# A change to a kernel

A Trainium2 kernel in raw Bass. Each change is traced through the code before it is run; then its result is given, and at the end why.

## The inputs

From the reference program:

~~~python
kernel_name = 'mk_recurrent_d1_jaxref_r4_cfdb0b'
_drawn_inputs = setup_inputs
def setup_inputs(seed: int=0):
    np.random.seed(seed)
    _w = jnp.asarray
    def _L0_attn_setup():
        import jax, jax.numpy as jnp
        import numpy as np
        B, T, D, H = (4, 512, 256, 16)
        HD = D // H
        def l2_norm(x, eps=1e-12):
            return x / jnp.maximum(jnp.linalg.norm(x, axis=-1, keepdims=True), eps)
        key = jax.random.key(seed)
        ks = jax.random.split(key, 11)
        std = 0.02
        w = lambda k, shape: jax.random.normal(k, shape, jnp.float32) * std
        return dict(x=jax.random.normal(ks[0], (B, T, D), jnp.float32), Wq=w(ks[1], (D, D)), Wk=w(ks[2], (D, D)), Wv=w(ks[3], (D, D)), Wgamma=w(ks[4], (D, H)), Wf1=w(ks[5], (D, HD)), Wf2=w(ks[6], (HD, D)), Wog1=w(ks[7], (D, HD)), Wog2=w(ks[8], (HD, D)), norm_w=jnp.ones((D,), jnp.float32), Wo=w(ks[9], (D, D)))
    _L0_attn_in = _L0_attn_setup()
    def _L0_ffn_setup():
        import jax, jax.numpy as jnp
        import numpy as np
        B, S, D = (2, 512, 256)
        E, K, DFF = (8, 2, 4 * 256)
        EPS_GATE = 1e-08
        EPS_LN = 1e-05
        key = jax.random.key(seed)
        ks = jax.random.split(key, 4)
        scaled = lambda k, shape, fan: jax.random.normal(k, shape, jnp.float32) / np.sqrt(fan).astype(np.float32)
        return {'x': jax.random.normal(ks[0], (B, S, D), jnp.float32), 'Wg': scaled(ks[1], (D, E), D), 'bg': jnp.zeros((E,), jnp.float32), 'W1': scaled(ks[2], (E, D, DFF), D), 'b1': jnp.zeros((E, DFF), jnp.float32), 'W2': scaled(ks[3], (E, DFF, D), DFF), 'b2': jnp.zeros((E, D), jnp.float32), 'gamma': jnp.ones((D,), jnp.float32), 'beta': jnp.zeros((D,), jnp.float32)}
    _L0_ffn_in = _L0_ffn_setup()
    _d = {'L0_attn_x': _L0_attn_in['x'], 'L0_attn_Wq': _L0_attn_in['Wq'], 'L0_attn_Wk': _L0_attn_in['Wk'], 'L0_attn_Wv': _L0_attn_in['Wv'], 'L0_attn_Wgamma': _L0_attn_in['Wgamma'], 'L0_attn_Wf1': _L0_attn_in['Wf1'], 'L0_attn_Wf2': _L0_attn_in['Wf2'], 'L0_attn_Wog1': _L0_attn_in['Wog1'], 'L0_attn_Wog2': _L0_attn_in['Wog2'], 'L0_attn_norm_w': _L0_attn_in['norm_w'], 'L0_attn_Wo': _L0_attn_in['Wo'], 'L0_ffn_Wg': _L0_ffn_in['Wg'], 'L0_ffn_bg': _L0_ffn_in['bg'], 'L0_ffn_W1': _L0_ffn_in['W1'], 'L0_ffn_b1': _L0_ffn_in['b1'], 'L0_ffn_W2': _L0_ffn_in['W2'], 'L0_ffn_b2': _L0_ffn_in['b2'], 'L0_ffn_gamma': _L0_ffn_in['gamma'], 'L0_ffn_beta': _L0_ffn_in['beta']}
    _x0 = _d['L0_attn_x']
    _d['L0_attn_x'] = jax.random.normal(jax.random.fold_in(jax.random.key(seed), 1), (8, 512, 256), dtype=_x0.dtype)
    del _x0
    return _d
def setup_inputs(seed=0):
    import zlib
    import numpy as np
    out = dict(_drawn_inputs(seed))
    spreads = {'L0_attn_norm_w': (1.0, 0.2),
     'L0_ffn_bg': (0.0, 0.1),
     'L0_ffn_b1': (0.0, 0.365),
     'L0_ffn_b2': (0.0, 0.1),
     'L0_ffn_gamma': (1.0, 0.2),
     'L0_ffn_beta': (0.0, 0.404)}
    factors = {'L0_attn_Wgamma': 8.0,
     'L0_attn_Wf1': 8.0,
     'L0_attn_Wf2': 8.0,
     'L0_attn_Wog1': 8.0,
     'L0_attn_Wog2': 8.0}
    for name, (base, spread) in spreads.items():
        noise = np.random.default_rng([zlib.crc32(name.encode()), seed]).standard_normal(out[name].shape)
        drawn = base * np.exp(spread * noise) if base else spread * noise
        out[name] = jnp.asarray(drawn.astype(out[name].dtype))
    for name, factor in factors.items():
        out[name] = (out[name] * factor).astype(out[name].dtype)
    return out
~~~

## The kernel

This version passes the check below. Parts that the changes do not touch are left out, as marked.

~~~python
from contextlib import ExitStack
import concourse.bass as bass
from concourse import mybir
F32 = mybir.dt.float32
ALU = mybir.AluOpType
ACT = mybir.ActivationFunctionType
AX = mybir.AxisListType
P = 128
B, T, D = 8, 512, 256
H, HD = 16, 16
E, DFF = 8, 1024
KC = D // P
FC = DFF // P
NT = B * T // P
# ... lines 15 to 17 left out
MT = 256
MH = MT // P
NM = (2 * B * T - E) // MT + E
RING = 16
NP = RING // 2
NCH = T // RING
ROW = HD + 1
CHAIN = 9
EPS = 1e-5
ZR = 3
ZP = P
ZN = NM * MT // (ZP * ZR)
RS = 4
OB = 6
SL = 4
FR = 16
# ... lines 34 to 42 stand in the diff
RB = 3
GATED = 3
SHARED = 7
LAND0, LAND_STEP = 390.0, 15.9
PAIR_STEP = 3.83
def build(nc, x, wq, wk, wv, wgamma, wf1, wf2, wog1, wog2, norm_w, wo,
          wg, bg, w1, b1, w2, b2, gamma, beta, out):
    ctx = ExitStack()
    with ctx:
# ... lines 52 to 55 left out
        def sem(name):
            return ctx.enter_context(nc.semaphore(name))
        rec_d = nc.dram_tensor("rec_d", [NCH, RING, B, H, REC], F32, kind="Internal").ap()
# ... lines 59 to 61 left out
        x_acc = sb("x_acc", [P, NT, XW])
        ident = sb("ident", [P, P])
        tri = sb("tri", [P, P])
        ones = sb("ones", [P, P])
# ... lines 66 to 70 left out
        wo_sb = sb("wo_sb", [P, KC, D])
# ... lines 72 to 81 left out
        stats = sb("stats", [P, NT, 6])
        nmean = sb("nmean", [P, NT])
        var = sb("var", [P, NT])
        rstd = sb("rstd", [P, NT])
        shift = sb("shift", [P, NT])
        lt = sb("lt", [P, 3, 8])
        neghalf = sb("neghalf", [P, NT])
# ... lines 89 to 93 left out
        xTs = [xT2[:, n, :, :] for n in range(2)]
        t1 = [sb(f"t1_{n}", [2 * HD, P]) for n in range(2)]
        work = sb("work", [P, 32 * D])
# ... lines 97 to 129 left out
        gT = sb("gT", [P, 2, KC, 2 * P])
        o4 = YR * 2 * GM * D
        yab = wts[:, 0:o4].rearrange("p (r c g d) -> p r c g d", r=YR, c=2, g=GM)
        yn = wts[:, o4:o4 + 2 * GM * D].rearrange("p (u d) -> p u d", u=2 * GM)
        rbh = sb("rbh", [P, RB, RING, REC])
        state = sb("state", [P, SR, HD, HD])
        prod_a = sb("prod_a", [P, NP, 3, HD, ROW])
# ... lines 137 to 139 left out
        cross = sb("cross", [P, 2, NP, HD])
        pair = sb("pair", [P, 2, NP])
        obh = sb("obh", [P, OB, RING, HD])
        psA = [ps(f"psA{n}", [P, 512]) for n in range(2)]
        psB = [ps(f"psB{n}", [P, 512]) for n in range(2)]
# ... lines 145 to 159 stand in the diff
        s_pool0 = sem("s_pool0")
        s_id = sem("s_id")
        s_st = sem("s_st")
# ... lines 163 to 208 left out
        s_hb = sem("s_hb")
        s_y = sem("s_y")
        s_ys = sem("s_ys")
# ... lines 212 to 218 left out
        s_yl = [sem(f"s_yl{n}") for n in range(YR)]
        s_yab = sem("s_yab")
# ... lines 221 to 223 left out
        s_g2 = sem("s_g2")
        s_rb = [sem(f"s_rb{n}") for n in range(RB)]
# ... lines 226 to 232 left out
        s_og = sem("s_og")
        s_od = [sem(f"s_od{n}") for n in range(OB)]
        s_fl = [sem(f"s_fl{n}") for n in range(SL)]
# ... lines 236 to 244 stand in the diff
        s_sgm = sem("s_sgm")
        s_xl = [sem(f"s_xl{n}") for n in range(SL)]
        s_res = sem("s_res")
        s_out = [sem(f"s_out{n}") for n in range(SL)]
# ... lines 249 to 255 left out
        xs_v = xs_d.rearrange("(t s p) d -> t p s d", s=MH, p=P)
        y_v = y_d[0:2 * NT * P, :].rearrange("(c g n p) d -> c g p n d", c=2, n=GM, p=P)
# ... lines 258 to 269 left out
        def prepared(c):
            return 8 * min(c + 1, SHARED + 1) + (c >= SHARED) + 3 * max(0, c - SHARED)
        def shared(g):
            return g // NP >= SHARED
# ... lines 274 to 279 stand in the diff
            n, u = g % NP, g // NP % RB
            wide = [P, 2, HD, HD]
            rows = rbh[:, u, 2 * n:2 * n + 2, :].rearrange("p j c -> p (j c)")[:, F_:2 * REC - F_ + 2 * A_]
# ... lines 283 to 285 left out
        def read_left(eng, g):
            n, u = (g - 1) % NP, (g - 1) // NP % RB
            eng.tensor_tensor(prod_q[:, g % SR, 0, :, 0:HD], state[:, g % SR, :, :],
                              over_v(rbh[:, u, 2 * n + 1, Q_:Q_ + HD]), ALU.mult).then_inc(s_q, 1)
        def read_found(eng, g):
            n, u = g % NP, g // NP % RB
            eng.tensor_tensor(prod_q[:, g % SR, 1, :, 0:HD], state[:, g % SR, :, :],
                              over_v(rbh[:, u, 2 * n, Q_:Q_ + HD]), ALU.mult).then_inc(s_q, 1)
        def read_both(eng, g):
            n, u = g % NP, g // NP % RB
# ... lines 296 to 300 left out
        def _(sp):
            def load_x(g):
                for n in range(*STATS[g]):
                    sp.dma_start(x_acc[:, n, 0:D], x_v[n]).then_inc(s_x[g], 16)
# ... lines 305 to 309 left out
            for w, lo, hi in ((wv, 0, D), (wgamma, D, D + H), (wg, D + H, D + H + E)):
                sp.dma_start(w_vgg[:, :, lo:hi], w.rearrange("(c p) n -> p c n", p=P)).then_inc(s_w, 16)
# ... lines 312 to 317 left out
            sp.dma_start(wo_sb[:, :, :], wo.rearrange("(c p) n -> p c n", p=P)).then_inc(s_c, 16)
# ... lines 319 to 337 left out
            def next_chunk(c):
                sp.wait_ge(s_og, c + 1)
                sp.wait_ge(s_recd[(c + RB) % RS], 16 * ((c + RB) // RS + 1))
# ... lines 341 to 356 left out
            for u in range(2):
                sp.wait_ge(s_yd[u], 16 * MH * ((NM + 1 - u) // 2))
            def fetch(n):
                sp.wait_ge(s_od[n % OB], 16 * (n // OB + 1))
                if n >= FR:
                    sp.wait_ge(s_oT, n - FR + 1)
                if n >= SL:
                    sp.wait_ge(s_fb, n - SL + 1)
                sp.dma_start(f_on[:, n % FR, :], o_r[n]).then_inc(s_fl[n % SL], 16)
            def fetch_x(n):
                if n >= SL:
                    sp.wait_ge(s_out[n % SL], 16 * (n // SL))
                sp.dma_start(fx[:, n % SL, :], x_v[n]).then_inc(s_xl[n % SL], 16)
            def store(n):
                sp.wait_ge(s_res, n + 1)
# ... lines 372 to 395 stand in the diff
        @block.gpsimd
        def _(pool):
            pool.memset(w_up[:, :], 0.0).then_inc(s_pool0, 1)
            pool.memset(zero[:, :], 0.0).then_inc(s_pool0, 1)
            pool.iota(x_acc[:, :, D + 1], [[P, NT]], base=0, channel_multiplier=1,
# ... lines 401 to 404 left out
            pool.memset(ident[:, :], 0.0).then_inc(s_id, 1)
            pool.memset(tri[:, :], 1.0).then_inc(s_id, 1)
            pool.memset(ones[:, :], 1.0).then_inc(s_id, 1)
            pool.memset(neghalf[:, :], -0.5).then_inc(s_id, 1)
# ... lines 409 to 416 left out
            def scales(g):
                lo, hi = STATS[g]
                pool.wait_ge(s_var, g + 1)
                pool.tensor_tensor(rstd[:, lo:hi], var[:, lo:hi], neghalf[:, lo:hi], ALU.pow).then_inc(s_pr, 1)
                pool.wait_ge(s_pr, g + 1)
                pool.tensor_tensor(shift[:, lo:hi], nmean[:, lo:hi], rstd[:, lo:hi], ALU.mult).then_inc(s_rstd, hi - lo)
            def factors(n, u, first, last):
# ... lines 424 to 432 left out
                pool.tensor_tensor(rinv[:, u, :], ssm[:, u, :], neghalf[:, 0:H], ALU.pow).then_inc(s_ng, 1)
# ... lines 434 to 446 left out
            def scatter(n, c):
                pool.indirect_dma_start(xs_d, bass.IndirectOffsetOnAxis(idx[:, 2 * n + c:2 * n + c + 1], 0),
                                        x_acc[:, n, :], None).then_inc(s_sc, 16)
# ... lines 450 to 452 left out
            pool.tensor_copy(x_acc[:, :, D], gs[:, 4, :]).then_inc(s_idx, 1)
            pool.tensor_scalar(x_acc[:, :, D + 1], x_acc[:, :, D + 1], float(NT * P), None, ALU.add).then_inc(s_idx, 1)
# ... lines 455 to 458 left out
            def number(t):
                v = t % 2
                pool.wait_ge(s_xg[v], 16 * (t // 2 + 1))
                if t >= 2:
                    pool.wait_ge(s_yd[v], 16 * MH * (t // 2))
                pool.tensor_copy(ids[:, v, :], xg[v][:, :, D + 1]).then_inc(s_ids, 1)
            def land(t, q):
                v = t % 2
                pool.wait_ge(s_ids, t + 1)
                if t >= 1:
                    pool.wait_ge(s_yd[1 - v], 16 * MH * ((t + 1) // 2))
                if t >= 2:
                    pool.wait_ge(s_yd[v], 16 * MH * (t // 2))
                pool.wait_ge(s_ys, t * MH + (q + 3))
                pool.indirect_dma_start(y_d, bass.IndirectOffsetOnAxis(ids[:, v, q:q + 1], 0),
                                        ysb[v][:, q, :], None).then_inc(s_yd[v], 16)
            def spreads(j):
                lo, hi = 2 * j, 2 * j + 2
                pool.wait_ge(s_sq, hi)
                pool.tensor_scalar(ysq[:, lo:hi], ysq[:, lo:hi], 1.0 / D, EPS, ALU.mult, ALU.add).then_inc(s_yp, 1)
                pool.wait_ge(s_yp, 2 * j + 1)
                pool.tensor_tensor(yrs[:, lo:hi], ysq[:, lo:hi], neghalf[:, lo:hi], ALU.pow).then_inc(s_yp, 1)
                pool.wait_ge(s_yp, 2 * j + 2)
                pool.wait_ge(s_ynm, j + 1)
                pool.tensor_tensor(ysh[:, lo:hi], ynm[:, lo:hi], yrs[:, lo:hi], ALU.mult).then_inc(s_yr, 1)
            def products(g):
                c, n = g // NP, g % NP
                pool.wait_ge(s_chain, g * CHAIN + 1)
                if n == 0 and c == SHARED:
                    pool.wait_ge(s_prep, prepared(c))
                if n == 0 and c > SHARED:
                    pool.wait_ge(s_pp, 3 * (c - SHARED))
# ... lines 491 to 494 left out
                    read_found(pool, g)
                else:
                    read_both(pool, g)
# ... lines 498 to 506 stand in the diff
                pool.tensor_tensor(fx[:, n % SL, :], fx[:, n % SL, :], f_sg[:, n % SL, :], ALU.add).then_inc(s_res, 1)
            def prepare_part(c, part):
                u, done = c % RB, 3 * (c - SHARED - 1)
                rows = rbh[:, u, :, :].rearrange("p (n j) c -> p n (j c)", j=2)
                wide = [P, NP, 2, HD]
# ... lines 512 to 515 left out
                if part == 0:
                    pool.wait_ge(s_rb[u], c // RB * 16 + 16)
# ... lines 518 to 522 left out
                    pool.wait_ge(s_pp, done + 2)
                    pool.tensor_tensor(fk, fk, both(REC + F_), ALU.mult).then_inc(s_pp, 1)
            number(0)
            landed = 0
# ... lines 527 to 556 stand in the diff
        @block.scalar
        def _(act):
            def normal(n):
                act.wait_ge(s_rstd, n + 1)
                act.activation(x_acc[:, n, 0:D], x_acc[:, n, 0:D], ACT.Identity, bias=shift[:, bass.ds(n, 1)],
                               scale=rstd[:, bass.ds(n, 1)]).then_inc(s_xn, 1)
            def turned(n, u, first):
# ... lines 564 to 567 left out
                act.activation(xTs[u][:, :, :], psT[u][:, 0:D].rearrange("p (c t) -> p c t", c=KC), ACT.Copy)\
# ... lines 569 to 571 left out
            def silus(n, u4, first, last):
# ... lines 573 to 579 left out
                act.activation(t1[u][:, :], psT[u][0:2 * HD, D:D + P], ACT.Copy).then_inc(s_t1, 1)
# ... lines 581 to 585 left out
                act.activation(sg[:, u, :], psA[u][:, :], ACT.Sigmoid).then_inc(s_sg, 1)
# ... lines 587 to 591 left out
                act.activation(gam[:, u, :], psB[u][:, D:D + H], ACT.Sigmoid).then_inc(s_gam, 1)
                act.activation(rec[:, u4, :, V_:V_ + HD], heads(psB[u][:, 0:D]), ACT.Copy).then_inc(s_v, 1)
# ... lines 594 to 609 left out
            act.activation(b1_sb[:, :], psT[0][:, 0:E * FC], ACT.Copy).then_inc(s_b1, 1)
            act.wait_ge(s_c, 16 * N_C)
            act.activation(wo_sb[:, 0, :], wo_sb[:, 0, :], ACT.Copy, scale=nw[:, 0:1]).then_inc(s_hb, 4)
            act.activation(wo_sb[:, 1, :], wo_sb[:, 1, :], ACT.Copy, scale=nw[:, 1:2]).then_inc(s_ys, 2)
# ... lines 614 to 626 left out
            def turn_rows(t, v):
                act.wait_ge(s_xgT, t + 1)
                act.activation(xgT[:, :, :], psT[0][:, :].rearrange("p (c t) -> p c t", c=KC), ACT.Copy).then_inc(s_xgs, 1)
            def expert_tile(t, v, first, last):
                e = act.value_load(etab[0:1, bass.ds(t, 1)], min_val=0, max_val=E - 1)
                for m in range(FC):
                    act.wait_ge(s_h, t * (FC // 2) + (m // 2 + 1))
                    act.activation(hT[:, m, :], psA[m // 2 % 2][:, m % 2 * MT:(m % 2 + 1) * MT], ACT.Gelu,
                                   bias=b1_sb[:, bass.ds(e * FC + m, 1)]).then_inc(s_hb, 1)
# ... lines 636 to 640 left out
                for q in range(MH):
                    act.wait_ge(s_y, t * MH + (q + 1))
                    if not first:
                        act.wait_ge(s_yd[v], (t // 2) * (16 * MH))
                    act.activation(ysb[v][:, q, :], psF[q][:, 0:D], ACT.Copy, scale=xg[v][:, q, D:D + 1]).then_inc(s_ys, 1)
                if last == 0:
                    load_w2(later, v)
                if last == 0:
                    act.wait_ge(s_ys, t * MH + (MH + 2))
# ... lines 650 to 666 left out
            for u in range(2):
                act.wait_ge(s_yd[u], 16 * MH * ((NM + 1 - u) // 2))
            def load_y(g):
                for c in range(2):
                    act.dma_start(yab[:, g % YR, c, :, :], y_v[c, g]).then_inc(s_yl[g % YR], 16)
            def summed(n):
                return sums[n // 2 % 2][:, n % 2 * D:(n % 2 + 1) * D]
            def moments(j):
                lo, hi = 2 * j, 2 * j + 2
                act.wait_ge(s_yab, j + 1)
                for n in range(lo, hi):
                    if j > 0:
                        act.wait_ge(s_sq, n - 1)
                    act.activation(junk[:, n % 2, :], summed(n), ACT.Copy, accum_out=ysum[:, n:n + 1]).then_inc(s_sum, 1)
                act.wait_ge(s_sum, hi)
                act.activation(ynm[:, lo:hi], ysum[:, lo:hi], ACT.Copy, scale=-1.0 / D).then_inc(s_ynm, 1)
                act.wait_ge(s_ynm, j + 1)
                for n in range(lo, hi):
                    act.activation(junk[:, n % 2, :], summed(n), ACT.Square, bias=ynm[:, n:n + 1],
                                   accum_out=ysq[:, n:n + 1]).then_inc(s_sq, 1)
            def normed(j):
                act.wait_ge(s_yr, j + 1)
                for n in range(2 * j, 2 * j + 2):
                    if j >= GM:
                        act.wait_ge(s_yT, j - GM + 1)
                    act.activation(yn[:, n % (2 * GM), :], summed(n), ACT.Identity, bias=ysh[:, n:n + 1],
                                   scale=yrs[:, n:n + 1]).then_inc(s_yn, 1)
            def silu_g(j):
                act.wait_ge(s_yT, j + 1)
                if j >= 2:
                    act.wait_ge(s_gB, j - 1)
                for c in range(KC):
                    act.activation(gT[:, j % 2, c, :], psT[0][:, c * 2 * P:(c + 1) * 2 * P], ACT.Silu,
# ... lines 700 to 736 stand in the diff
                pe.wait_ge(s_xn, n + 1)
                if not first:
                    pe.wait_ge(s_t1, n - 1)
                for c in range(KC):
                    mm = pe.transpose(psT[u][:, c * P:(c + 1) * P], x_acc[:, n, c * P:(c + 1) * P], ident[:, :])
                mm.then_inc(s_T, 1)
            def project(n, u, first, last):
# ... lines 744 to 746 left out
                for c in range(KC):
                    mm = pe.matmul(psT[u][0:2 * HD, D:D + P], w_low[:, c, :], xTs[u][:, c, :],
                                   start=(c == 0), stop=(c == KC - 1))
                mm.then_inc(s_L, 1)
                if not first:
                    pe.wait_ge(s_kq, n - 1)
                for c in range(KC):
                    mm = pe.matmul(psA[u][:, :], xTs[u][:, c, :], w_kq[:, c, :], start=(c == 0), stop=(c == KC - 1))
                mm.then_inc(s_A, 1)
# ... lines 756 to 758 left out
                for c in range(KC):
                    mm = pe.matmul(psB[u][:, 0:D + H + E], xTs[u][:, c, :], w_vgg[:, c, :],
                                   start=(c == 0), stop=(c == KC - 1))
                mm.then_inc(s_Bp, 1)
# ... lines 763 to 772 left out
            pe.transpose(psT[0][:, 0:E * FC], b1_rows[:, :], ident[0:E * FC, 0:E * FC]).then_inc(s_b1t, 1)
            pe.wait_ge(s_kq, NT)
            pe.wait_ge(s_lg, NT)
            pe.wait_ge(s_sel, 1)
# ... lines 777 to 782 stand in the diff
                for c in range(KC):
                    for q in range(MH):
                        mm = pe.transpose(psT[0][:, c * MT + q * P:c * MT + (q + 1) * P],
                                          xg[v][:, q, c * P:(c + 1) * P], ident[:, :])
                mm.then_inc(s_xgT, 1)
            def expert_tile(t, v, nth, last):
# ... lines 789 to 791 left out
                for m in range(FC):
                    if m % 2 == 0:
                        pe.wait_ge(s_hb, t * FC + (m + 2))
                    for c in range(KC):
                        mm = pe.matmul(psA[m // 2 % 2][:, m % 2 * MT:(m % 2 + 1) * MT], w1_sb[v][:, c, m * P:(m + 1) * P],
                                       xgT[:, c, :], start=(c == 0), stop=(c == KC - 1))
                    if m % 2 == 1:
                        mm.then_inc(s_h, 1)
# ... lines 800 to 802 left out
                for q in range(MH):
                    pe.wait_ge(s_ys, t * MH + (q + 1))
                    for m in range(FC):
                        if q == 0:
                            pe.wait_ge(s_hb, t * FC + (m + 5))
                        pe.matmul(psF[q][:, 0:D], hT[:, m, q * P:(q + 1) * P], w2_sb[v][:, m, :],
                                  start=(m == 0), stop=False)
                    pe.matmul(psF[q][:, 0:D], ones[0:1, :], b2_flat[:, bass.ds(e * D, D)], start=False, stop=True)\
                        .then_inc(s_y, 1)
            turn_rows(0, 0, 0)
            with pe.Fori(0, (NM - 1) // 2) as tp:
                for v in range(2):
                    expert_tile(tp * 2 + v, v, tp, False)
            expert_tile(NM - 1, 0, (NM - 1) // 2, True)
            def add_experts(j):
                g = j // 2
                pe.wait_ge(s_yl[g % YR], 32 * (g // YR + 1))
                if j >= 2:
                    pe.wait_ge(s_yn, 2 * (j - 1))
                for n in range(2 * j, 2 * j + 2):
                    for c in range(2):
                        mm = pe.matmul(sums[j % 2][:, n % 2 * D:(n % 2 + 1) * D], ident[:, :], yab[:, g % YR, c, n % GM, :],
                                       start=(c == 0), stop=(c == 1))
# ... lines 826 to 833 stand in the diff
                    for n in range(2 * j, 2 * j + 2):
                        mm = pe.transpose(psT[0][:, (2 * c + n % 2) * P:(2 * c + n % 2 + 1) * P],
                                          yn[:, n % (2 * GM), c * P:(c + 1) * P], ident[:, :])
                mm.then_inc(s_yT, 1)
            def turn_back(j):
                pe.wait_ge(s_gT, KC * (j + 1))
                if j > 0:
                    pe.wait_ge(s_g2, 2 * j)
                for n in range(2):
                    for c in range(KC):
# ... lines 844 to 874 stand in the diff
                st = stats[:, lo:hi, :]
                n = hi - lo
                me, mo, ve, vo = st[:, :, 1], st[:, :, 4], st[:, :, 2], st[:, :, 5]
                dve.tensor_tensor(lt[:, 1, 0:n], me, mo, ALU.subtract).then_inc(count, 1)
                dve.tensor_tensor(lt[:, 0, 0:n], me, mo, ALU.add).then_inc(count, 1)
                dve.tensor_tensor(lt[:, 2, 0:n], ve, vo, ALU.add).then_inc(count, 1)
                dve.wait_ge(count, at + 1)
                dve.scalar_tensor_tensor(out=lt[:, 1, 0:n], in0=lt[:, 1, 0:n], scalar=D / 4.0, in1=lt[:, 1, 0:n],
                                         op0=ALU.mult, op1=ALU.mult).then_inc(count, 1)
                dve.wait_ge(count, at + 2)
                dve.tensor_scalar(nmean[:, lo:hi], lt[:, 0, 0:n], -0.5, None, ALU.mult).then_inc(count, 1)
                dve.wait_ge(count, at + 4)
                dve.tensor_tensor(lt[:, 2, 0:n], lt[:, 2, 0:n], lt[:, 1, 0:n], ALU.add).then_inc(count, 1)
                dve.wait_ge(count, at + 6)
            def in_stats(g):
                lo, hi = STATS[g]
                dve.wait_ge(s_x[g], 16 * (hi - lo))
                for n in range(lo, hi):
                    dve.bn_stats(stats[:, n, :], x_acc[:, n, 0:D]).then_inc(s_st, 1)
                dve.wait_ge(s_st, hi)
                spread(lo, hi, s_stc, 6 * g)
                dve.tensor_scalar(var[:, lo:hi], lt[:, 2, 0:hi - lo], 1.0 / D, EPS, ALU.mult, ALU.add).then_inc(s_var, 1)
# ... lines 897 to 907 left out
            def square_sums(n):
                u = n % 2
                dve.wait_ge(s_v, n + 1)
                dve.tensor_tensor(logits[:, n, :], psB[u][:, D + H:D + H + E], bg_bc[:, :], ALU.add).then_inc(s_lg, 1)
# ... lines 912 to 914 left out
                dve.tensor_reduce(ss[:, u, :], heads(ksq), AX.X, ALU.add).then_inc(s_ss, 1)
# ... lines 916 to 926 left out
            def route():
# ... lines 928 to 940 left out
                dve.tensor_tensor(ex, logits[:, :, :], over_e(0), ALU.subtract).then_inc(s_gt, 1)
# ... lines 942 to 955 left out
                dve.tensor_tensor(sel.rearrange("p (t e) -> p t e", e=E), m1, m2, ALU.add).then_inc(s_sel, 1)
# ... lines 957 to 961 left out
                dve.tensor_tensor(x_acc[:, :, D], gs[:, 2, :], gs[:, 0, :], ALU.mult).then_inc(s_gate1, 1)
# ... lines 963 to 970 left out
                link(dve.tensor_tensor(nte[:, 2, :], nte[:, 1, :], nte[:, 0, :], ALU.subtract))
                link(dve.tensor_scalar(nte[:, 2, :], nte[:, 2, :], float(MT), None, ALU.mult))
                link(dve.tensor_tensor(cum[:, :, :], cum[:, :, :], tot[:, :, :], ALU.subtract))
                link(dve.tensor_tensor(cum[:, :, :], cum[:, :, :], psT[0][:, 0:NT * E].rearrange("p (t e) -> p t e", e=E), ALU.add))
                link(dve.tensor_tensor(cum[:, :, :], cum[:, :, :], nte[:, 2, :].unsqueeze(1).broadcast_to(wide), ALU.add))
                for c, mask in enumerate((m1, m2)):
                    link(dve.tensor_tensor(mask, mask, cum[:, :, :], ALU.mult))
                    link(dve.tensor_reduce(slot[:, :, c], mask, AX.X, ALU.add))
                across = [P, NM, E - 1]
                link(dve.tensor_tensor(cmpt[:, :, :], tidx[:, :].unsqueeze(2).broadcast_to(across),
                                       nte[:, 1, 0:E - 1].unsqueeze(1).broadcast_to(across), ALU.is_ge))
                link(dve.tensor_reduce(etab_f[:, :], cmpt[:, :, :], AX.X, ALU.add))
                dve.tensor_copy(etab[:, :], etab_f[:, :]).then_inc(s_slot, 2)
            def out_stats(n):
                dve.wait_ge(s_fl[n % SL], 16 * (n // SL + 1))
# ... lines 986 to 1000 stand in the diff
                k1, q1 = tok[:, :, 0, K_:K_ + HD], tok[:, :, 0, Q_:Q_ + HD]
                first = prepared(c - 1)
                dve.tensor_tensor(cross[:, 1, :, :], a2, k1, ALU.mult).then_inc(s_prep, 1)
# ... lines 1004 to 1009 left out
                dve.tensor_reduce(pair[:, :, :], cross[:, :, :, :], AX.X, ALU.add).then_inc(s_prep, 1)
                dve.wait_ge(s_prep, first + 6)
                dve.tensor_tensor(f1, f1, f2_, ALU.mult).then_inc(s_prep, 1)
                if c >= SHARED:
                    dve.tensor_copy(home_a, a1).then_inc(s_prep, 1)
                dve.wait_ge(s_prep, prepared(c))
            def prepared_rows(c, u):
                dve.wait_ge(s_pp, 3 * (c - SHARED))
                dve.wait_ge(s_chain, c * NP * CHAIN)
                tok = rbh[:, u, :, :].rearrange("p (n j) c -> p n j c", j=2)
                dve.tensor_copy(prod_a[:, :, 0:3:2, :, HD], tok[:, :, :, V_:V_ + HD]).then_inc(s_prep, 1)
                dve.tensor_copy(home_a, tok[:, :, 0, A_:A_ + HD]).then_inc(s_prep, 1)
                dve.tensor_reduce(pair[:, :, :], cross[:, :, :, :], AX.X, ALU.add).then_inc(s_prep, 1)
# ... lines 1023 to 1025 left out
            def sum_row(g, side):
                row = 2 * g - 1 + side
                c = row // RING
                dve.wait_ge(s_q, min(2 * g + 1, T))
                dve.wait_ge(s_chain, min(g + 1, T // 2) * CHAIN)
                if row % RING == 0 and c >= OB:
                    dve.wait_ge(s_od[c % OB], c // OB * 16)
                dve.tensor_reduce(obh[:, c % OB, row % RING, :], prod_q[:, g % SR, side, :, :], AX.X, ALU.add).then_inc(s_o, 1)
            def two_steps(g, tile=None):
# ... lines 1035 to 1047 left out
                dve.tensor_reduce(ubuf[:, par, :, :], prod_a[:, n, 0:3:2, :, :], AX.X, ALU.add).then_inc(s_chain, 1)
# ... lines 1049 to 1065 left out
                dve.tensor_tensor(decayed, decayed, outer[:, 0, :, :], ALU.add).then_inc(s_chain, 1)
# ... lines 1067 to 1071 left out
                dve.tensor_tensor(new, decayed, outer[:, 1, :, :], ALU.add).then_inc(s_chain, 2)
                if g > 1:
                    sum_row(g - 2, 1)
            def two_shared_steps(g, out_tile=None):
                n, u, par = g % NP, g // NP % RB, g % 2
                old, new = state[:, g % SR, :, :], state[:, (g + 1) % SR, :, :]
                u1, u2, raw = home_u[:, par, 0, :], home_u[:, par, 1, :], ubuf[:, par, 1, :]
                done = g * CHAIN + 1
                dve.wait_ge(s_chain, done)
                dve.tensor_tensor(prod_a[:, n, 0, :, 0:HD], old, over_v(home_a[:, n, :]), ALU.mult).then_inc(s_chain, 1)
                sum_row(g - 2, 0)
                dve.wait_ge(s_chain, done + 1)
                dve.tensor_reduce(u1, prod_a[:, n, 0, :, :], AX.X, ALU.add).then_inc(s_chain, 1)
                sum_row(g - 2, 1)
                dve.wait_ge(s_chain, done + 2)
                dve.tensor_tensor(home_o, over_v(rbh[:, u, 2 * n, K_:K_ + HD]), over_k(u1), ALU.mult).then_inc(s_chain, 1)
                dve.wait_ge(s_dec, g + 1)
                dve.tensor_reduce(raw, prod_a[:, n, 2, :, :], AX.X, ALU.add).then_inc(s_chain, 1)
                dve.tensor_scalar(prod_q[:, g % SR, 1, :, HD], u1, pair[:, 0, n:n + 1], None, ALU.mult).then_inc(s_chain, 1)
                dve.wait_ge(s_chain, done + 4)
                dve.scalar_tensor_tensor(out=u2, in0=u1, scalar=pair[:, 1, n:n + 1], in1=raw, op0=ALU.mult, op1=ALU.add)\
                    .then_inc(s_chain, 1)
                dve.wait_ge(s_chain, done + 3)
                dve.tensor_tensor(home_o, prod_a[:, n, 1, :, 0:HD], home_o, ALU.add).then_inc(s_chain, 1)
# ... lines 1096 to 1112 stand in the diff
                if c <= SHARED:
                    prepare(c, u)
                else:
                    prepared_rows(c, u)
                for n in range(NP):
                    if slots is not None and slots + n == NT + 1:
                        route()
                    if n == GATED and 0 < c <= SHARED:
# ... lines 1121 to 1127 stand in the diff
            in_stats(1)
            dve.wait_ge(s_w, 16 * N_W)
            for n in range(HEAD):
                silu(n)
# ... lines 1132 to 1134 left out
                if n + 1 < HEAD:
                    scale_k(n)
                    scale_a(n)
            for r in range(SR):
                dve.memset(prod_q[:, r, 0, :, HD], 0.0).then_inc(s_pad, 1)
# ... lines 1140 to 1146 stand in the diff
                for side in range(2):
                    sum_row(g, side)
# ... lines 1149 to 1155 stand in the diff
            gated(NT - 1)
_INS = ['L0_attn_x', 'L0_attn_Wq', 'L0_attn_Wk', 'L0_attn_Wv', 'L0_attn_Wgamma', 'L0_attn_Wf1', 'L0_attn_Wf2',
        'L0_attn_Wog1', 'L0_attn_Wog2', 'L0_attn_norm_w', 'L0_attn_Wo', 'L0_ffn_Wg', 'L0_ffn_bg', 'L0_ffn_W1',
        'L0_ffn_b1', 'L0_ffn_W2', 'L0_ffn_b2', 'L0_ffn_gamma', 'L0_ffn_beta']
_OUTS = [((B, T, D), 'float32')]
# ... lines 1161 to 1178 left out
~~~

## The check

Each version is built for the chip and then run in the instruction-level simulator with its race detector on. The run must end, and the outputs must be finite and agree with the reference within bounds. A version can fail by a data race, a semaphore race, a deadlock, NaN or inf, wrong values, a read of memory that it has not written, or a refusal by the build. The simulator fills memory that was never written with NaN and refuses most reads of bytes that still belong to an earlier tile.

## Change 1, to the kernel above

~~~diff
--- before.py
+++ after.py
@@ -34,9 +34,12 @@
 XW = D + 2
 HEAD = 4
 WOVEN = NCH - 4
+FIRST = WOVEN * NP - 3
+OUTS = T // 2 - FIRST
+LATE = OUTS - 2
 LAG = 5
 STATS = ((0, 4), (4, 8), (8, 16), (16, 24), (24, 32))
-NORMS = tuple((q, q + 4) for q in range(0, NT - 4, 4)) + ((NT - 4, NT - 1), (NT - 1, NT))
+NORMS = tuple((q, q + 4) for q in range(0, NT - 4, 4)) + ((NT - 4, NT - 2), (NT - 2, NT - 1), (NT - 1, NT))
 GM = 4
 YR = 3
 SR = 4
@@ -145,15 +148,16 @@
         psF = [ps(f"psF{n}", [P, 512]) for n in range(2)]
         psT = [ps(f"psT{n}", [P, 512]) for n in range(2)]
         sums = [psF[0], psF[1]]
-        home_a = psT[1][:, 0:NP * HD].rearrange("p (n k) -> p n k", n=NP)
         home_u = psB[1][:, 0:4 * HD].rearrange("p (r j v) -> p r j v", r=2, j=2)
         home_o = psB[1][:, 4 * HD:4 * HD + HD * HD].rearrange("p (v k) -> p v k", v=HD)
-        oTs = xTs
+        home_a = psB[1][:, 4 * HD + HD * HD:4 * HD + HD * HD + NP * HD].rearrange("p (n k) -> p n k", n=NP)
         sel = gw[:, 0, :, :].rearrange("p t e -> p (t e)")
         b2_flat = b2_sb[:, :, :].rearrange("a e n -> a (e n)")
         f_on = work[:, 0:FR * D].rearrange("p (u d) -> p u d", u=FR)
         fx, f_sg = (work[:, (FR + n * SL) * D:(FR + (n + 1) * SL) * D].rearrange("p (u d) -> p u d", u=SL)
                     for n in range(2))
+        o5 = (FR + 2 * SL) * D
+        oTs = work[:, o5:o5 + 4 * D].rearrange("p (u h c t) -> p u h c t", u=2, h=2, c=KC)
         s_x = [sem(f"s_x{n}") for n in range(len(STATS))]
         s_w = sem("s_w")
         s_c = sem("s_c")
@@ -236,9 +240,9 @@
         s_fb = sem("s_fb")
         s_fs = sem("s_fs")
         s_fv = sem("s_fv")
-        s_fp = sem("s_fp")
         s_fr = sem("s_fr")
-        s_on = sem("s_on")
+        s_ws = sem("s_ws")
+        s_wc = sem("s_wc")
         s_oT = sem("s_oT")
         s_oTs = sem("s_oTs")
         s_s = sem("s_s")
@@ -274,6 +278,8 @@
         def gate_outputs(eng, c):
             eng.tensor_tensor(obh[:, c % OB, :, :], obh[:, c % OB, :, :], rbh[:, c % RB, :, O_:O_ + HD], ALU.mult)\
                 .then_inc(s_og, 1)
+        def projected(n):
+            return psA[(n + 1) // 2 % 2 if n == NT - 1 else n // 2 % 2][:, n % 2 * D:(n % 2 + 1) * D]
         def over_v(row):
             return row.unsqueeze(1).broadcast_to([P, HD, HD])
         def decay_and_read(eng, g):
@@ -372,24 +378,26 @@
                 sp.dma_start(out_v[n], fx[:, n % SL, :]).then_inc(s_out[n % SL], 16)
             for n in range(2):
                 fetch(n)
-            for s in range((NCH - WOVEN) * NP):
-                if s + 2 < NT - 1:
+            for s in range(OUTS):
+                if s + 2 < NT - 2:
                     fetch(s + 2)
+                if s + 2 == LATE:
+                    fetch(NT - 2)
                 if s >= LAG + 1:
                     store(s - LAG - 1)
-                if s + 2 >= LAG:
+                if LAG <= s + 2 < NT + LAG:
                     fetch_x(s + 2 - LAG)
-                if s % NP == GATED:
-                    c = WOVEN + s // NP - 1
+                if (FIRST + s) % NP == GATED:
+                    c = (FIRST + s) // NP - 1
                     sp.wait_ge(s_og, c + 1)
                     if c + RB < NCH:
                         load_chunk(c + RB, c % RB)
                     store_chunk(c)
             store_chunk(NCH - 1)
             fetch(NT - 1)
-            for n in range((NCH - WOVEN) * NP - LAG - 1, NT):
+            for n in range(OUTS - LAG - 1, NT):
                 store(n)
-                if n + 3 < NT:
+                if OUTS + 2 - LAG <= n + 3 < NT:
                     fetch_x(n + 3)
             for u in range(SL):
                 sp.wait_ge(s_out[u], 16 * (NT // SL))
@@ -498,9 +506,7 @@
             def out_scales(q):
                 lo, hi = NORMS[q]
                 pool.wait_ge(s_fv, q + 1)
-                pool.tensor_tensor(rstd[:, lo:hi], var[:, lo:hi], neghalf[:, lo:hi], ALU.pow).then_inc(s_fp, 1)
-                pool.wait_ge(s_fp, q + 1)
-                pool.tensor_tensor(shift[:, lo:hi], nmean[:, lo:hi], rstd[:, lo:hi], ALU.mult).then_inc(s_fr, hi - lo)
+                pool.tensor_tensor(rstd[:, lo:hi], var[:, lo:hi], neghalf[:, lo:hi], ALU.pow).then_inc(s_fr, hi - lo)
             def sum_up(n):
                 pool.wait_ge(s_xl[n % SL], 16 * (n // SL + 1))
                 pool.wait_ge(s_sgm, n + 1)
@@ -527,30 +533,30 @@
             for g in range(SHARED * NP, T // 2):
                 products(g)
                 ready = LAND0 + landed // MH * LAND_STEP
-                if landed < NM * MH and (g - SHARED * NP) * PAIR_STEP + LAND0 >= ready or g >= WOVEN * NP - 1:
+                if landed < NM * MH and (g - SHARED * NP) * PAIR_STEP + LAND0 >= ready or g >= FIRST - 1:
                     while landed < NM * MH:
                         t, q = divmod(landed, MH)
                         land(t, q)
                         if q == 0 and t + 1 < NM:
                             number(t + 1)
                         landed += 1
-                        if g < WOVEN * NP - 1:
+                        if g < FIRST - 1:
                             break
                 if g % NP == GATED and g // NP > SHARED:
                     pool.wait_ge(s_o, g // NP * RING)
                     gate_outputs(pool, g // NP - 1)
                 if 4 <= g % NP < 7 and g // NP + 1 < NCH:
                     prepare_part(g // NP + 1, g % NP - 4)
-                s = g - WOVEN * NP
+                s = g - FIRST
                 if s >= 0:
                     for q, (lo, hi) in enumerate(NORMS):
-                        if s == hi:
+                        if s == (hi if hi < NT - 1 else LATE + 1) and hi < NT:
                             out_scales(q)
                     if s > LAG:
                         sum_up(s - LAG - 1)
-                    if s % 2 == 0:
+                    if s % 2 == 0 and s < NT:
                         spreads(s // 2)
-            for n in range((NCH - WOVEN) * NP - LAG - 1, NT):
+            for n in range(OUTS - LAG - 1, NT):
                 if n == NT - 1:
                     out_scales(len(NORMS) - 1)
                 sum_up(n)
@@ -700,37 +706,33 @@
                                    bias=gb[:, 1, c:c + 1], scale=gb[:, 0, c:c + 1]).then_inc(s_gT, 1)
             def turned_back(j):
                 act.wait_ge(s_gB, j + 1)
-                act.activation(x_acc[:, 2 * j:2 * j + 2, 0:D], psB[0][:, :].rearrange("p (n d) -> p n d", n=2), ACT.Copy)\
-                    .then_inc(s_g2, 2)
-            def out_normed(n):
-                act.wait_ge(s_fr, n + 1)
-                act.activation(f_on[:, n % FR, :], f_on[:, n % FR, :], ACT.Identity, bias=shift[:, n:n + 1],
-                               scale=rstd[:, n:n + 1]).then_inc(s_on, 1)
-            def out_turned(n):
-                act.wait_ge(s_oT, n + 1)
-                if n >= 2:
-                    act.wait_ge(s_s, n - 1)
-                act.activation(oTs[n % 2][:, :, :], psT[0][:, 0:D].rearrange("p (c t) -> p c t", c=KC), ACT.Copy)\
-                    .then_inc(s_oTs, 1)
+                act.activation(x_acc[:, 2 * j:2 * j + 2, 0:D], psB[0][:, :].rearrange("p (n d) -> p n d", n=2), ACT.Copy,
+                               scale=float(D) ** 0.5).then_inc(s_g2, 2)
+            def out_turned(lo, hi):
+                k = lo // 2
+                act.wait_ge(s_oT, hi)
+                if k >= 2:
+                    act.wait_ge(s_s, 2 * k - 2)
+                act.activation(oTs[:, k % 2, lo % 2:lo % 2 + hi - lo, :, :],
+                               psT[1][:, lo % 2 * D:(lo % 2 + hi - lo) * D].rearrange("p (h c t) -> p h c t", c=KC, t=P),
+                               ACT.Copy).then_inc(s_oTs, hi - lo)
             for g in range(YR):
                 load_y(g)
             moments(0)
             for j in range(NT // 2):
                 normed(j)
-                if j % 2 == 1 and j // 2 + YR < NT // GM:
-                    act.wait_ge(s_yab, j + 1)
-                    load_y(j // 2 + YR)
+                if j > 0:
+                    out_turned(2 * j - 2, 2 * j)
+                    turned_back(j - 1)
                 if j + 1 < NT // 2:
                     moments(j + 1)
+                if j % 2 == 0 and j // 2 + YR < NT // GM:
+                    act.wait_ge(s_yab, j + 2)
+                    load_y(j // 2 + YR)
                 silu_g(j)
-                if j > 0:
-                    for n in (2 * j - 2, 2 * j - 1):
-                        out_normed(n)
-                        out_turned(n)
-                turned_back(j)
+            turned_back(NT // 2 - 1)
             for n in range(NT - 2, NT):
-                out_normed(n)
-                out_turned(n)
+                out_turned(n, n + 1)
         @block.tensor
         def _(pe):
             def turn(n, u, first):
@@ -777,6 +779,11 @@
             pe.wait_ge(s_b1, 1)
             pe.matmul(psT[0][:, 0:NT * E], tri[:, :], sel, start=True, stop=True).then_inc(s_cnt, 1)
             pe.matmul(psT[1][:, 0:NT * E], ones[:, :], sel, start=True, stop=True).then_inc(s_cnt, 1)
+            pe.wait_ge(s_hb, 4)
+            pe.wait_ge(s_ys, 2)
+            for c in range(KC):
+                mm = pe.matmul(psB[0][:, 0:D], ones[:, :], wo_sb[:, c, :], start=(c == 0), stop=(c == KC - 1))
+            mm.then_inc(s_ws, 1)
             pe.wait_ge(s_slot, 2)
             def turn_rows(t, v, nth):
                 pe.wait_ge(s_xg[v], nth * 16 + 16)
@@ -826,8 +833,6 @@
                 mm.then_inc(s_yab, 1)
             def turn_y(j):
                 pe.wait_ge(s_yn, 2 * j + 2)
-                if j > 1:
-                    pe.wait_ge(s_oTs, 2 * j - 2)
                 if j > 0:
                     pe.wait_ge(s_gT, KC * j)
                 for c in range(KC):
@@ -844,31 +849,40 @@
                         mm = pe.transpose(psB[0][:, n * D + c * P:n * D + (c + 1) * P], gT[:, j % 2, c, n * P:(n + 1) * P],
                                           ident[:, :])
                 mm.then_inc(s_gB, 1)
-            def out_rows(n):
-                v = n % 2
-                pe.wait_ge(s_on, n + 1)
-                if n >= 1:
-                    pe.wait_ge(s_oTs, n)
+            def out_turn(n):
+                pe.wait_ge(s_fl[n % SL], 16 * (n // SL + 1))
+                if n >= 2:
+                    pe.wait_ge(s_oTs, n if n == NT - 1 else n // 2 * 2)
                 for c in range(KC):
-                    mm = pe.transpose(psT[0][:, c * P:(c + 1) * P], f_on[:, n % FR, c * P:(c + 1) * P], ident[:, :])
+                    mm = pe.transpose(psT[1][:, n % 2 * D + c * P:n % 2 * D + (c + 1) * P], f_on[:, n % FR, c * P:(c + 1) * P],
+                                      ident[:, :])
                 mm.then_inc(s_oT, 1)
+            def project_out(n):
                 pe.wait_ge(s_oTs, n + 1)
-                if n >= 2:
-                    pe.wait_ge(s_sgm, n - 1)
+                if n >= 4:
+                    pe.wait_ge(s_sgm, n - 1 if n == NT - 1 else n // 2 * 2 - 2)
                 for c in range(KC):
-                    mm = pe.matmul(psA[v][:, 0:D], oTs[v][:, c, :], wo_sb[:, c, :], start=(c == 0), stop=(c == KC - 1))
+                    mm = pe.matmul(projected(n), oTs[:, n // 2 % 2, n % 2, c, :], wo_sb[:, c, :],
+                                   start=(c == 0), stop=(c == KC - 1))
                 mm.then_inc(s_s, 1)
-            add_experts(0)
+            pe.wait_ge(s_wc, KC)
+            for j in range(2):
+                add_experts(j)
             for j in range(NT // 2):
-                if j + 1 < NT // 2:
-                    add_experts(j + 1)
+                if j > 0:
+                    turn_back(j - 1)
+                    for n in (2 * j - 2, 2 * j - 1):
+                        out_turn(n)
                 turn_y(j)
-                turn_back(j)
+                if j + 2 < NT // 2:
+                    add_experts(j + 2)
                 if j > 0:
                     for n in (2 * j - 2, 2 * j - 1):
-                        out_rows(n)
+                        project_out(n)
+            turn_back(NT // 2 - 1)
             for n in range(NT - 2, NT):
-                out_rows(n)
+                out_turn(n)
+                project_out(n)
         @block.vector
         def _(dve):
             def spread(lo, hi, count, at):
@@ -986,15 +1000,31 @@
                 dve.bn_stats(stats[:, n, :], f_on[:, n % FR, :]).then_inc(s_fb, 1)
             def out_spread(q):
                 lo, hi = NORMS[q]
+                st, n = stats[:, lo:hi, :], hi - lo
                 dve.wait_ge(s_fb, hi)
-                spread(lo, hi, s_fs, 6 * q)
-                dve.tensor_scalar(var[:, lo:hi], lt[:, 2, 0:hi - lo], 1.0 / D, EPS, ALU.mult, ALU.add).then_inc(s_fv, 1)
+                if q > 0:
+                    dve.wait_ge(s_fv, q)
+                dve.tensor_tensor(lt[:, 1, 0:n], st[:, :, 1], st[:, :, 4], ALU.subtract).then_inc(s_fs, 1)
+                dve.scalar_tensor_tensor(out=lt[:, 2, 0:n], in0=st[:, :, 2], scalar=D * EPS, in1=st[:, :, 5],
+                                         op0=ALU.add, op1=ALU.add).then_inc(s_fs, 1)
+                dve.wait_ge(s_fs, 3 * q + 1)
+                dve.scalar_tensor_tensor(out=lt[:, 1, 0:n], in0=lt[:, 1, 0:n], scalar=D / 4.0, in1=lt[:, 1, 0:n],
+                                         op0=ALU.mult, op1=ALU.mult).then_inc(s_fs, 1)
+                dve.wait_ge(s_fs, 3 * q + 3)
+                dve.tensor_tensor(var[:, lo:hi], lt[:, 2, 0:n], lt[:, 1, 0:n], ALU.add).then_inc(s_fv, 1)
             def gated(n):
-                dve.wait_ge(s_s, n + 1)
+                dve.wait_ge(s_s, min(n // 2 * 2 + 2, NT - 1) if n < NT - 1 else NT)
                 dve.wait_ge(s_g2, n + 1)
+                dve.wait_ge(s_fr, n + 1)
                 if n >= SL:
                     dve.wait_ge(s_res, n - SL + 1)
-                dve.tensor_tensor(f_sg[:, n % SL, :], psA[n % 2][:, 0:D], x_acc[:, n, 0:D], ALU.mult).then_inc(s_sgm, 1)
+                dve.scalar_tensor_tensor(out=f_sg[:, n % SL, :], in0=projected(n), scalar=rstd[:, n:n + 1],
+                                         in1=x_acc[:, n, 0:D], op0=ALU.mult, op1=ALU.mult).then_inc(s_sgm, 1)
+            def center_weight():
+                dve.wait_ge(s_ws, 1)
+                for c in range(KC):
+                    dve.scalar_tensor_tensor(out=wo_sb[:, c, :], in0=psB[0][:, 0:D], scalar=-1.0 / D, in1=wo_sb[:, c, :],
+                                             op0=ALU.mult, op1=ALU.add).then_inc(s_wc, 1)
             def prepare(c, u):
                 tok = rbh[:, u, :, :].rearrange("p (n j) c -> p n j c", j=2)
                 a1, a2, f1, f2_ = tok[:, :, 0, A_:A_ + HD], tok[:, :, 1, A_:A_ + HD], tok[:, :, 0, F_:F_ + HD], tok[:, :, 1, F_:F_ + HD]
@@ -1096,17 +1126,19 @@
                 dve.wait_ge(s_chain, done + 6)
                 dve.tensor_tensor(outer[:, 1, :, :], over_v(rbh[:, u, 2 * n + 1, K_:K_ + HD]), over_k(u2), ALU.mult)\
                     .then_inc(s_chain, 1)
-                if out_tile is not None and out_tile < NT - 1:
-                    out_stats(out_tile)
+                if out_tile is not None and (out_tile < NT - 2 or out_tile == LATE):
+                    out_stats(min(out_tile, NT - 2))
                 dve.wait_ge(s_chain, done + 8)
                 dve.tensor_tensor(new, home_o, outer[:, 1, :, :], ALU.add).then_inc(s_chain, 1)
-                if out_tile is not None and out_tile >= LAG:
+                if out_tile is not None and LAG <= out_tile < NT - 2 + LAG:
                     gated(out_tile - LAG)
                 for q, (lo, hi) in enumerate(NORMS):
-                    if out_tile is not None and out_tile == hi - 1 and hi < NT:
+                    if out_tile is not None and hi < NT and out_tile == (hi - 1 if hi < NT - 1 else LATE):
                         out_spread(q)
-            def chunk(c, u, slots=None, outs=None):
+            def chunk(c, u, slots=None):
                 dve.wait_ge(s_rb[u], c // RB * 16 + 16)
+                if c == SHARED - 1:
+                    center_weight()
                 if c == SHARED:
                     dve.wait_ge(s_v, NT)
                     dve.wait_ge(s_gam, NT)
@@ -1121,7 +1153,8 @@
                         dve.wait_ge(s_o, c * RING)
                         gate_outputs(dve, c - 1)
                     if shared(c * NP + n):
-                        two_shared_steps(c * NP + n, outs + n if outs is not None else None)
+                        g = c * NP + n
+                        two_shared_steps(g, g - FIRST if g >= FIRST else None)
                     else:
                         two_steps(c * NP + n, slots + n if slots is not None and slots + n <= NT else None)
             in_stats(0)
@@ -1140,7 +1173,7 @@
             dve.memset(state[:, 0, :, :], 0.0).then_inc(s_chain, 1)
             dve.wait_ge(s_pad, SR)
             for c in range(NCH):
-                chunk(c, c % RB, HEAD + c * NP if c < 4 else None, (c - WOVEN) * NP if c >= WOVEN else None)
+                chunk(c, c % RB, HEAD + c * NP if c < 4 else None)
             dve.wait_ge(s_chain, T // 2 * CHAIN + 1)
             read_left(dve, T // 2)
             for g in (T // 2 - 2, T // 2 - 1):
@@ -1149,7 +1182,7 @@
             sum_row(T // 2, 0)
             dve.wait_ge(s_o, NCH * RING)
             gate_outputs(dve, NCH - 1)
-            for n in range((NCH - WOVEN) * NP - LAG, NT - 1):
+            for n in range(OUTS - LAG, NT - 1):
                 gated(n)
             out_stats(NT - 1)
             out_spread(len(NORMS) - 1)
~~~

### Trace

1. The hunks, in order.
   - Constants: FIRST = 28*8-3 = 221, OUTS = 256-221 = 35, LATE = 33. NORMS now ends (24,28), (28,30), (30,31), (31,32), ten groups.
   - `home_a` moves from psT[1] to psB[1]. `oTs` moves to `work` with two pair slots.
   - Semaphores `s_fp` and `s_on` go; `s_ws` and `s_wc` come.
   - `projected(n)` places tile pairs in halves of a psA bank.
   - SP loop: fetch, store and chunk schedule over 35 steps.
   - Pool: `shift` goes, and the landing threshold, out_scales, sum_up and spreads are rescheduled.
   - ACT: `turned_back` scales by 16, `out_turned` works on pairs from psT[1], `out_normed` goes, and the loop is reordered.
   - PE: column sums of wo go into psB[0]; `turn_y` loses a wait; `out_turn` and `project_out` are split; the loop is reordered.
   - DVE: new out_spread, gated and center_weight, with out_tile = g - FIRST.

2. Does the algebra hold? The ones matmul over both c gives the column sum of the norm_w-scaled wo on every partition. `center_weight` adds -1/D of it, so x @ W' = (x-mean) @ W. The new var is ve+vo+D*EPS+D/4*(me-mo)^2, which is D times the old one. Its power -0.5 is rstd/16, and `scale=float(D) ** 0.5` restores the 16. Values agree.

3. Center-weight ordering. PE waits `s_hb` 4 and `s_ys` 2, the increments of the two ACT scalings of wo_sb. Later increments of both come from expert work that needs PE to go on, so nothing else can meet these waits. PE writes psB[0] after s_lg = 32. DVE increments s_lg after `s_v`, and ACT issues its gamma read before its V copy; the Trainium skill's PSUM page calls the ScalarE queue strict FIFO. DVE waits `s_ws` at chunk 6, while route ran in chunk 3 (4+24+5 = 33), so the sum does not wait on a later DVE step. `pe.wait_ge(s_wc, KC)` precedes every later psB[0] write and wo_sb read. Each DVE instruction has one PSUM tensor input. Closed.

4. psB[1]: home_u takes columns 0..64, home_o 64..320, home_a 320..448, within 512. Chunk 7 waits s_v and s_gam NT before `prepare` writes home_a. Only DVE then touches the bank, and each listed reader has one PSUM input. oTs takes work columns 6144..7168 of 8192. Aliases of `work` in left-out lines are not visible; PE and ACT touch oTs only after their expert phases.

5. PSUM banks in the output part. out_turn(2k) and (2k+1) fill halves of psT[1] after `s_oTs` 2k. ACT reads after s_oT = 2k+2, so never while the odd tile is written. For 31, PE waits s_oTs 31, past the read of 30. psT[0] is now turn_y alone, with `s_gT` KC*j guarding its reader, so the removed s_oTs wait protected nothing left there.

6. psA: pair k uses psA[k%2]. project_out(4) waits s_sgm 2, after tiles 0 and 1 were read. Tile 30 goes to psA[1] and waits 28, tiles 26 and 27 being read. Tile 31 goes to psA[0] upper half and waits 30, tiles 28 and 29 being read. gated(0) waits s_s 2, gated(30) min(32,31) = 31, gated(31) 32. No read meets a PE write in its bank. The second group's start flag clears bits in the shared bank, but the first group is already complete.

7. oTs slots: out_turned for k waits s_s 2k-2, the projections of pair k-2. At k = 15 that is 28, covering tiles 26 and 27. The view `(u h c t)` gives t = 128, and the psT[1] view has matching [h,c,t].

8. DVE statistics. out_stats runs for 0..29 at steps 0..29, for 30 at step 33, for 31 in the tail. s_fb reaches hi before each spread. s_fs grows three per q: waits 3q+1 and 3q+3 cover the subtract, then both later writes. `s_fv` q protects lt from the previous group's last read. Pool out_scales runs at s = 4, 8 .. 28, 30, then 34 for (30,31), and in the tail for 31. s_fr totals 32.

9. Could gated block the chain for ever? gated(n) runs at s = n+5. For n = 4 (s = 9), s_fr 5 is met by Pool at s = 8, whose s_fv came at DVE step 7. s_res 1 comes from Pool s = 6. The pair's projection is in PE iteration 3, needing normed(3), hence spreads(3) at Pool s = 6. For n = 28 (s = 33), PE iteration 15 needs spreads(15) at s = 30 and fetch(29) at SP s = 27. All precede.

10. PE against ACT. PE iteration j needs silu_g(j-1), turned_back(j-2) and out_turned of j-2, all from ACT iterations up to j-1. ACT iteration j does normed(j), then takes out_turn and turn_back from before PE's turn_y(j), then moments(j+1), whose add_experts(j+1) ran in PE iteration j-1. silu_g(j) takes turn_y(j). add_experts(j+2) waits s_yn 2(j+1), normed(j). Group 3 loads at ACT j = 0 after s_yab 2 and is needed at PE j = 4. No cycle.

11. SP. Chunks 27, 28, 29, 30 are stored at s = 6, 14, 22, 30; fetches of tiles 27, 28, 29, 30 come at s = 25, 26, 27, 31. DVE step 33 needs fetch(30) and finds it. Chunk 30 is loaded at s = 6 and 31 at s = 14, ahead of g = 240 and 248. fetch_x covers 0..31 for s = 3..34, so the tail's `32 <= n+3 < 32` adds none. Stores run 0..28 in the loop and 29..31 after. s_fl is now also awaited by PE; fetch(n+4) is issued after s_fb n+1, which implies fetch(n) landed in full, so the count cannot be met by a mix.

12. Tail. gated covers 0..29 in steps and 30 after. gated(30) needs s_fr 31 (Pool s = 34, s_fv from step 33), s_g2 31, and project_out(30). Store of chunk 31, fetch(31), out_turn(31), s_sgm 30, out_scales(9), gated(31) and sum_up(31) follow in line. Landing all at g = 220 depends on experts only, not on later DVE steps.

13. Weighed together, no fault emerges. The riskiest new access is project_out(31) into psA[0], closed by the s_sgm 30 wait; the late fetch of tile 30 is next, closed by the chunk-30 store at s = 30. Residual doubt lies in the left-out aliases of `work`. The forecast is a pass.

Verdict before the run: it passes the check (chance of passing: 87 in 100).

### Result

The version passed the check. It also gave the right result on a Trainium2 chip.

## Why change 1 passed

A near version failed with a data race:

~~~text
PsumBankConflict: PSUM bank conflict (core 0): DVE READ(psA0) and the earlier PE WRITE(psA0) both use PSUM bank 0, partitions 0-31, and nothing orders them: the earlier instruction is PE instruction #1829 and engine DVE is only synchronized with PE instructions through #1809.
Prior Instruction I-5542 :  PE Matmult out=[dt.float32@psA0_set+256:[[512, 128], [1, 256]]] in=[dt.float32@wo_sb_set+256:[[512, 128], [1, 256]], dt.float32@work_set+6784:[[8192, 128], [1, 128]]] start_tensor_calc=False stop_tensor_calc=True tile_size=(128, 128) tile_position=(0, 0)  update:S[s_s]++1
[cut]
~~~

From that version to this one (the hunks that bear on the fault; 5 others are left out):

~~~diff
--- before.py
+++ after.py
@@ -279,5 +280,5 @@
                 .then_inc(s_og, 1)
         def projected(n):
-            return psA[n % 2][:, n // 2 % 2 * D:(n // 2 % 2 + 1) * D]
+            return psA[(n + 1) // 2 % 2 if n == NT - 1 else n // 2 % 2][:, n % 2 * D:(n % 2 + 1) * D]
         def over_v(row):
             return row.unsqueeze(1).broadcast_to([P, HD, HD])
@@ -858,5 +861,5 @@
                 pe.wait_ge(s_oTs, n + 1)
                 if n >= 4:
-                    pe.wait_ge(s_sgm, n - 3)
+                    pe.wait_ge(s_sgm, n - 1 if n == NT - 1 else n // 2 * 2 - 2)
                 for c in range(KC):
                     mm = pe.matmul(projected(n), oTs[:, n // 2 % 2, n % 2, c, :], wo_sb[:, c, :],
@@ -1011,5 +1014,5 @@
                 dve.tensor_tensor(var[:, lo:hi], lt[:, 2, 0:n], lt[:, 1, 0:n], ALU.add).then_inc(s_fv, 1)
             def gated(n):
-                dve.wait_ge(s_s, n + 1)
+                dve.wait_ge(s_s, min(n // 2 * 2 + 2, NT - 1) if n < NT - 1 else NT)
                 dve.wait_ge(s_g2, n + 1)
                 dve.wait_ge(s_fr, n + 1)
~~~

The easiest place to break is a DVE read of psA next to a PE write of the same bank. Here `projected(n)` puts a pair into one bank, and `gated` waits `min(n // 2 * 2 + 2, NT - 1)`, so it reads only after both halves are written. `project_out` waits `n // 2 * 2 - 2` on `s_sgm`, so both tiles of the pair two back have been read. Tile 31 goes to the upper half of psA[0] behind `s_sgm` 30, while tile 30 is in psA[1].

The near version used `psA[n % 2]`, with tiles n and n+2 in different halves of one bank. `project_out(n)` waited only `n - 3`, which covers tiles up to n-4, and `gated(n)` waited only `n + 1`. Nothing ordered `gated(n)` against the projection of n+2.

The message fits. The PE output is `psA0_set+256`, and `work_set+6784` is 6144 + 512 + 128: second pair slot, even tile, c = 1, so a tile with n % 4 = 2. The reader is likely the tile two before it; the message does not name the tile.

The rule is in the message and in the Trainium skill's PSUM page: guard by bank and quadrant, because disjoint columns still collide.

The trace in hindsight. The forecast was right. Step 6 decided it: pair k in psA[k%2], waits of 2, 28 and 30 on `s_sgm`, and `gated` waits of 2, 31 and 32 all recount correctly. Step 10's list is incomplete: `project_out` of pair j-1 also waits for `out_turned(2 * j - 2, 2 * j)` in ACT iteration j, and `turn_y(j)` for `normed(j)`. Both are issued before ACT needs `turn_y(j)`, so no cycle arises. Step 13 named tile 31 as the riskiest access; the near failure shows the same hazard class on ordinary even tiles, which step 6 also covered. Step 4 left the unprinted aliases of `work` open; the pass found no fault from them in the simulator, and the chip result was right.

To carry over. When two tiles are packed into halves of one PSUM bank, check that the reader waits for every write to that bank and that the next writer waits for every read of it, including the odd tiles at the end. Disjoint columns do not help.
